# A change to a kernel

A Trainium2 kernel in Tile for eight cores. Each change is traced through the code before it is run; then its result is given, and at the end why.

## The inputs

From the reference program:

~~~python
kernel_name = 'mk_seq_preln_d1_jaxref_r8_ee266e'
~~~

The reference program's inputs, by name, type and shape, before any split over the cores:

~~~text
L0_attn_x: bfloat16 [16, 256, 256]
L0_attn_w_q_down: bfloat16 [192, 256]
L0_attn_q_norm_w: bfloat16 [192]
L0_attn_w_q_nope: bfloat16 [2048, 192]
L0_attn_w_q_rope: bfloat16 [1024, 192]
L0_attn_w_kv_down: bfloat16 [64, 256]
L0_attn_kv_norm_w: bfloat16 [64]
L0_attn_w_k_nope: bfloat16 [2048, 64]
L0_attn_w_v_up: bfloat16 [2048, 64]
L0_attn_w_k_rope: bfloat16 [64, 256]
L0_attn_w_o: bfloat16 [256, 2048]
L0_ffn_up_kernel: bfloat16 [256, 1024]
L0_ffn_up_bias: bfloat16 [1024]
L0_ffn_down_kernel: bfloat16 [1024, 256]
L0_ffn_down_bias: bfloat16 [256]
~~~

## The kernel

This version passes the check below.

~~~python
import numpy as np
import ml_dtypes
import concourse.bass as bass
import concourse.tile as tile
from concourse import mybir
from concourse.kernels.custom_comms.mesh import tile_mesh_allgather_device
ALL = ("core_a", "core_b", "hbm")
GROUPS = [list(range(8))]
F32 = mybir.dt.float32
BF = mybir.dt.bfloat16
I32 = mybir.dt.int32
U16 = mybir.dt.uint16
AF = mybir.ActivationFunctionType
OP = mybir.AluOpType
AX = mybir.AxisListType
SHIFT = 55.0
SCALE = 192.0 ** -0.5
def input_shard_spec():
    return {
        "L0_attn_x": (ALL, None, None),
        "L0_attn_w_v_up": (ALL, None),
        "L0_attn_w_o": (None, ALL),
        "L0_ffn_up_kernel": (None, ALL),
        "L0_ffn_down_kernel": (ALL, None),
    }
def _tables():
    inv = 1.0 / 10000.0 ** (np.arange(0, 64, 2, dtype=np.float32) / 64.0)
    fr = np.arange(256, dtype=np.float32)[:, None] * inv[None, :]
    cos, sin = np.cos(fr), np.sin(fr)
    q = np.stack([np.tile(cos.T, (4, 1)), np.tile(sin.T, (4, 1))], axis=1)
    k = np.stack([cos.reshape(2, 128, 32), sin.reshape(2, 128, 32)], axis=0)
    k = k.transpose(2, 1, 0, 3)
    k = np.ascontiguousarray(k).astype(np.float32).reshape(128, 128)
    first = np.concatenate([np.eye(128).astype(ml_dtypes.bfloat16).view(np.float32), k], axis=1)
    return np.ascontiguousarray(first), q.astype(ml_dtypes.bfloat16)
def kernel(tc, ins, outs):
    nc = tc.nc
    out = outs[0]
    x = ins["L0_attn_x"]
    cst_np, qtab_np = _tables()
    cst_d = nc.inline_tensor(cst_np, name="cst")
    qtab_d = nc.inline_tensor(qtab_np, name="qtab")
    with (
        tc.sbuf_pool(name="const", bufs=1) as cp,
        tc.sbuf_pool(name="work", bufs=2) as wk,
        tc.psum_pool(name="ps_s", bufs=2) as ps_s,
        tc.psum_pool(name="ps_o", bufs=2) as ps_o,
        tc.psum_pool(name="ps_m", bufs=2) as ps_m,
    ):
        def C(shape, dt, name):
            return cp.tile(shape, dt, name=name)
        def psm(shape, dt, name):
            return ps_m.tile(shape, dt, name=name, tag="m")
        cst = C([128, 192], F32, "cst")
        ident = cst[:, 0:64].bitcast(BF)
        ktab = cst[:, 64:192].rearrange("p (t c d) -> p t c d", t=2, c=2)
        x_sb = C([128, 4, 256], BF, "x_sb")
        natq = C([96, 2, 256], BF, "natq")
        natk = C([128, 256], BF, "natk")
        wq = C([128, 8, 2, 192], BF, "wq")
        wk_ = C([128, 8, 2, 64], BF, "wk_")
        wr = C([128, 8, 192], BF, "wr")
        qtab = C([128, 2, 256], BF, "qtab_sb")
        nw = C([128, 256], BF, "nw")
        upb = C([8, 128], BF, "upb")
        upw = C([128, 2, 128], BF, "upw")
        dnw = C([128, 256], BF, "dnw")
        wv = C([128, 2, 64], BF, "wv")
        wo = C([128, 2, 256], BF, "wo")
        dbias = C([128, 256], BF, "dbias")
        def row(name, n):
            return ins[name][:].rearrange("(a b) -> a b", a=1).broadcast_to([128, n])
        xr = x[:, :, :].rearrange("b (s p) h -> p (b s) h", p=128)
        nc.sync.dma_start(out=x_sb[:, 0:2, :], in_=xr[:, 0:2, :])
        nc.scalar.dma_start(out=cst[:], in_=cst_d[:, :])
        nc.sync.dma_start(out=natq[:], in_=ins["L0_attn_w_q_down"][:, :].rearrange("(a p) h -> p a h", p=96))
        nc.sync.dma_start(out=natk[0:64, :], in_=ins["L0_attn_w_kv_down"][:, :])
        nc.sync.dma_start(out=natk[64:128, :], in_=ins["L0_attn_w_k_rope"][:, :])
        nc.sync.dma_start(out=x_sb[:, 2:4, :], in_=xr[:, 2:4, :])
        nc.sync.dma_start(out=wr[:], in_=ins["L0_attn_w_q_rope"][:, :].rearrange("(r j) q -> r j q", j=8))
        nc.sync.dma_start(out=nw[:, 0:192], in_=row("L0_attn_q_norm_w", 192))
        nc.sync.dma_start(out=nw[:, 192:256], in_=row("L0_attn_kv_norm_w", 64))
        nc.sync.dma_start(out=wq[:], in_=ins["L0_attn_w_q_nope"][:, :].rearrange("(h p e) q -> p h e q", p=128, e=2))
        nc.sync.dma_start(out=wk_[:], in_=ins["L0_attn_w_k_nope"][:, :].rearrange("(h p e) q -> p h e q", p=128, e=2))
        nc.sync.dma_start(out=qtab[:], in_=qtab_d[:, :, :])
        nc.sync.dma_start(out=upw[:], in_=ins["L0_ffn_up_kernel"][:, :].rearrange("(k p) f -> p k f", p=128))
        nc.sync.dma_start(out=dnw[:], in_=ins["L0_ffn_down_kernel"][:, :])
        nc.sync.dma_start(out=wo[:], in_=ins["L0_attn_w_o"][:, :].rearrange("(k p) v -> p k v", p=128))
        nc.sync.dma_start(out=wv[:], in_=ins["L0_attn_w_v_up"][:, :].rearrange("(h v) l -> v h l", v=128))
        nc.sync.dma_start(out=upb[:], in_=ins["L0_ffn_up_bias"][:].rearrange("(a b) -> a b", a=8))
        nc.sync.dma_start(out=dbias[:], in_=row("L0_ffn_down_bias", 256))
        nshift = C([128, 1], F32, "nshift")
        nc.vector.memset(nshift[:], -SHIFT)
        nhalf = C([128, 4], F32, "nhalf")
        nc.gpsimd.memset(nhalf[:], -0.5)
        kt_tok = C([128, 4, 129], BF, "kt_tok")
        nc.gpsimd.memset(kt_tok[:, :, 128:129], 1.0)
        def rsqrt_cols(dst, src, n, eps):
            nc.gpsimd.tensor_scalar(dst, src, eps, None, op0=OP.add)
            nc.gpsimd.tensor_tensor(dst, dst, nhalf[:, 0:n], op=OP.pow)
        st = C([128, 4, 6], F32, "st")
        mv = C([128, 4, 2], F32, "mv")
        rs1 = C([128, 4], F32, "rs1")
        xn = C([128, 4, 256], BF, "xn")
        xnT = C([128, 2, 512], BF, "xnT")
        cqT0 = C([128, 512], BF, "cqT0")
        cqT1 = C([64, 512], BF, "cqT1")
        Kp = C([128, 512], BF, "Kp")
        ss = C([128, 4, 2], F32, "ss")
        rr = C([128, 4, 2], F32, "rr")
        wT = C([128, 2, 320], BF, "wT")
        junk = C([128, 192], BF, "junk")
        def ln1(b):
            for t in (2 * b, 2 * b + 1):
                nc.vector.bn_stats(st[:, t, :], x_sb[:, t, :])
                nc.vector.bn_aggr(mv[:, t, :], st[:, t, :])
            rsqrt_cols(rs1[:, 2 * b:2 * b + 2], mv[:, 2 * b:2 * b + 2, 1], 2, 1e-5)
            for t in (2 * b, 2 * b + 1):
                nc.vector.tensor_scalar(xn[:, t, :], x_sb[:, t, :], mv[:, t, 0:1], rs1[:, t:t + 1], op0=OP.subtract, op1=OP.mult)
        ln1(0)
        for kk in range(2):
            p = psm([128, 320], BF, "wTp")
            cs = slice(kk * 128, kk * 128 + 128)
            for a in range(2):
                nc.tensor.transpose(p[:, a * 96:a * 96 + 96], natq[:, a, cs], ident[0:96, 0:96])
            nc.tensor.transpose(p[:, 192:320], natk[:, cs], ident)
            nc.scalar.copy(wT[:, kk, :], p[:])
        ln1(1)
        R0 = C([128, 2, 16, 4, 8], BF, "R0")
        R1 = C([64, 2, 16, 4, 8], BF, "R1")
        def rope_weights():
            pb = ps_s.tile([128, 2, 8, 128], BF, name="pb", tag="s")
            for j in range(8):
                nc.tensor.transpose(pb[:, 0, j, :], wr[:, j, 0:128], ident)
            for j in range(8):
                nc.tensor.transpose(pb[0:64, 1, j, :], wr[:, j, 128:192], ident)
            s0 = pb[:, 0, :, :].rearrange("p j (h a d) -> p a h d j", h=16, a=2)
            s1 = pb[0:64, 1, :, :].rearrange("p j (h a d) -> p a h d j", h=16, a=2)
            nc.scalar.copy(R0[:, 0], s0[:, 0])
            nc.scalar.copy(R0[:, 1], s0[:, 1])
            nc.scalar.copy(R1[:, 0], s1[:, 0])
            nc.vector.tensor_copy(R1[:, 1], s1[:, 1])
        def proj(b):
            bs = slice(b * 256, b * 256 + 256)
            T = (2 * b, 2 * b + 1)
            p = psm([128, 2, 256], BF, "xnTp")
            for i, t in enumerate(T):
                for kk in range(2):
                    nc.tensor.transpose(p[:, kk, i * 128:i * 128 + 128], xn[:, t, kk * 128:kk * 128 + 128], ident)
            nc.scalar.copy(xnT[:, :, bs], p[:])
            pr = ps_s.tile([128, 2, 512], F32, name="pr", tag="s")
            for i, t in enumerate(T):
                for kk in range(2):
                    nc.tensor.matmul(pr[:, i, 0:320], lhsT=xnT[:, kk, t * 128:t * 128 + 128], rhs=wT[:, kk, :], start=(kk == 0), stop=(kk == 1))
            for i, t in enumerate(T):
                nc.scalar.activation(junk[:, 0:192], pr[:, i, 0:192], AF.Square, scale=192.0 ** -0.5, accum_out=ss[:, t, 0:1])
                nc.scalar.activation(junk[:, 0:64], pr[:, i, 192:256], AF.Square, scale=0.125, accum_out=ss[:, t, 1:2])
            s2 = ss[:, 2 * b:2 * b + 2, :].rearrange("p t c -> p (t c)")
            r2 = rr[:, 2 * b:2 * b + 2, :].rearrange("p t c -> p (t c)")
            rsqrt_cols(r2, s2, 4, 1e-6)
            m1 = wk.tile([128, 2, 2, 32], F32, name="m1")
            m2 = wk.tile([128, 2, 2, 32], F32, name="m2")
            for i in range(2):
                prk = pr[:, i, 256:320].rearrange("p (a d) -> p a d", a=2)
                cosb = ktab[:, i, 0:1, :].broadcast_to([128, 2, 32])
                sinb = ktab[:, i, 1:2, :].broadcast_to([128, 2, 32])
                nc.vector.tensor_tensor(m1[:, i], prk, cosb, op=OP.mult)
                nc.vector.tensor_tensor(m2[:, i], prk, sinb, op=OP.mult)
            kk_ = kt_tok[:, 2 * b:2 * b + 2, :]
            nc.gpsimd.tensor_tensor(kk_[:, :, 0:32], m1[:, :, 0, :], m2[:, :, 1, :], op=OP.subtract)
            nc.gpsimd.tensor_tensor(kk_[:, :, 32:64], m1[:, :, 1, :], m2[:, :, 0, :], op=OP.add)
            p2 = psm([128, 3, 256], BF, "p2")
            for i, t in enumerate(T):
                cq = wk.tile([128, 192], BF, name="cq")
                nc.vector.scalar_tensor_tensor(cq[:], pr[:, i, 0:192], rr[:, t, 0:1], nw[:, 0:192], op0=OP.mult, op1=OP.mult)
                nc.vector.scalar_tensor_tensor(kt_tok[:, t, 64:128], pr[:, i, 192:256], rr[:, t, 1:2], nw[:, 192:256], op0=OP.mult, op1=OP.mult)
                ts = slice(i * 128, i * 128 + 128)
                nc.tensor.transpose(p2[:, 0, ts], cq[:, 0:128], ident)
                nc.tensor.transpose(p2[0:64, 1, ts], cq[:, 128:192], ident)
                nc.tensor.transpose(p2[:, 2, ts], kt_tok[:, t, 0:128], ident)
            nc.vector.tensor_copy(cqT0[:, bs], p2[:, 0, :])
            nc.scalar.copy(cqT1[:, bs], p2[0:64, 1, :])
            nc.scalar.copy(Kp[:, bs], p2[:, 2, :])
        M0 = C([128, 1024], BF, "M0")
        M1 = C([64, 1024], BF, "M1")
        def absorbed_weights(which):
            M, n, qs = ((M0, 128, slice(0, 128)), (M1, 64, slice(128, 192)))[which]
            pa = ps_s.tile([128, 2, 512], F32, name="pa", tag="s")
            for J in range(8):
                for e in range(2):
                    for h2 in range(2):
                        ps = slice(64 * h2, 64 * h2 + 64)
                        nc.tensor.matmul(pa[0:n, h2, J * 64:J * 64 + 64], lhsT=wq[ps, J, e, qs], rhs=wk_[ps, J, e, :], start=(e == 0), stop=(e == 1))
            Mv = M[:].rearrange("p (j h l) -> p j h l", j=8, h=2)
            nc.scalar.copy(Mv[:, :, 0, :], pa[0:n, 0, :].rearrange("p (j l) -> p j l", j=8))
            nc.vector.tensor_copy(Mv[:, :, 1, :], pa[0:n, 1, :].rearrange("p (j l) -> p j l", j=8))
        Qps, abs_, t1s, t3s = [], [], [], []
        for b in range(2):
            Qps.append(C([128, 16, 256], BF, f"Qp{b}"))
            abs_.append(C([128, 2, 4, 256], BF, f"ab{b}"))
            t1s.append(C([128, 4, 256], BF, f"t1{b}"))
            t3s.append(C([128, 4, 256], BF, f"t3{b}"))
        def rope_mm(b, g):
            bs = slice(b * 256, b * 256 + 256)
            pr2 = psm([128, 2, 256], F32, "pr2")
            for a in range(2):
                l0 = R0[:, a, 4 * g:4 * g + 4].rearrange("p h d j -> p (h d j)")
                l1 = R1[:, a, 4 * g:4 * g + 4].rearrange("p h d j -> p (h d j)")
                nc.tensor.matmul(pr2[:, a, :], lhsT=l0, rhs=cqT0[:, bs], start=True, stop=False)
                nc.tensor.matmul(pr2[:, a, :], lhsT=l1, rhs=cqT1[:, bs], start=False, stop=True)
            nc.scalar.copy(abs_[b][:, :, g, :], pr2[:])
        def rope_rot(b, g2):
            gs = slice(2 * g2, 2 * g2 + 2)
            A, B = abs_[b][:, 0, gs, :], abs_[b][:, 1, gs, :]
            t1, t3 = t1s[b], t3s[b]
            cosb = qtab[:, 0:1, :].broadcast_to([128, 2, 256])
            sinb = qtab[:, 1:2, :].broadcast_to([128, 2, 256])
            t2 = wk.tile([128, 2, 256], BF, name="t2")
            t4 = wk.tile([128, 2, 256], BF, name="t4")
            nc.vector.tensor_tensor(t1[:, gs], A, cosb, op=OP.mult)
            nc.vector.tensor_tensor(t2[:], B, sinb, op=OP.mult)
            nc.vector.tensor_tensor(t1[:, gs], t1[:, gs], t2[:], op=OP.subtract)
            nc.vector.tensor_tensor(t3[:, gs], B, cosb, op=OP.mult)
            nc.vector.tensor_tensor(t4[:], A, sinb, op=OP.mult)
            nc.vector.tensor_tensor(t3[:, gs], t3[:, gs], t4[:], op=OP.add)
            Qv = Qps[b][:].rearrange("p (g h) q -> p g h q", h=4)
            for h4 in range(4):
                ps = slice(32 * h4, 32 * h4 + 32)
                nc.sync.dma_start(out=Qv[0:32, gs, h4, :], in_=t1[ps, gs, :])
                nc.sync.dma_start(out=Qv[32:64, gs, h4, :], in_=t3[ps, gs, :])
        def latent(b, jj):
            bs = slice(b * 256, b * 256 + 256)
            Q2 = Qps[b][:].rearrange("p (j e) q -> p j e q", e=2)
            pl = psm([128, 2, 256], F32, "pl")
            for j in range(2):
                J = jj * 2 + j
                nc.tensor.matmul(pl[:, j, :], lhsT=M0[:, J * 128:J * 128 + 128], rhs=cqT0[:, bs], start=True, stop=False)
                nc.tensor.matmul(pl[:, j, :], lhsT=M1[:, J * 128:J * 128 + 128], rhs=cqT1[:, bs], start=False, stop=True)
            nc.scalar.copy(Q2[64:128, 2 * jj:2 * jj + 2, 0, :], pl[0:64, :, :])
            nc.vector.tensor_copy(Q2[64:128, 2 * jj:2 * jj + 2, 1, :], pl[64:128, :, :])
        proj(0)
        rope_weights()
        for g in range(2):
            rope_mm(0, g)
        rope_rot(0, 0)
        for g in range(2, 4):
            rope_mm(0, g)
        rope_rot(0, 1)
        for hh in range(2):
            absorbed_weights(hh)
        for jj in range(4):
            latent(0, jj)
        proj(1)
        vps = psm([128, 8], BF, "vps")
        nc.tensor.transpose(vps[:], upb[:], ident[0:8, 0:8])
        vcol = C([128, 8], F32, "vcol")
        nc.vector.tensor_copy(vcol[:], vps[:])
        pack = C([128, 768], BF, "pack")
        pall = C([128, 8, 768], BF, "pall")
        pq = psm([128, 4, 128], BF, "pq")
        for kk in range(2):
            nc.tensor.transpose(pq[:, kk, :], upw[:, kk, :], ident)
            nc.tensor.transpose(pq[:, 2 + kk, :], dnw[:, kk * 128:kk * 128 + 128], ident)
        wt_ = C([128, 16, 32], BF, "wt_")
        nc.scalar.copy(wt_[:].rearrange("p a b -> p (a b)"), pq[:].rearrange("p a b -> p (a b)"))
        qa = C([128, 16, 32], BF, "qa")
        wa = C([128, 16, 32], BF, "wa")
        nc.vector.tensor_scalar(
            wa[:].rearrange("p a b -> p (a b)").bitcast(U16), wt_[:].rearrange("p a b -> p (a b)").bitcast(U16),
            0x7FFF, None, op0=OP.bitwise_and,
        )
        amax = C([128, 16], F32, "amax")
        nc.vector.tensor_reduce(amax[:], wa[:], axis=AX.X, op=OP.max)
        nc.vector.tensor_scalar(amax[:], amax[:], 1e-30, None, op0=OP.max)
        p2e = C([128, 16], F32, "p2e")
        nc.vector.tensor_scalar(p2e[:].bitcast(I32), amax[:].bitcast(I32), 0x7F800000, None, op0=OP.bitwise_and)
        scl = C([128, 16], F32, "scl")
        nc.vector.tensor_scalar(scl[:], p2e[:], 0.25, None, op0=OP.mult)
        isc = C([128, 16], F32, "isc")
        nc.vector.reciprocal(isc[:], scl[:])
        QE = nc.gpsimd
        QE.tensor_tensor(qa[:], wa[:], isc[:].unsqueeze(2).broadcast_to([128, 16, 32]), op=OP.mult)
        qf = qa[:].rearrange("p a b -> p (a b)")
        g1 = C([128, 512], BF, "g1")
        g2_ = C([128, 512], BF, "g2")
        g3 = C([128, 512], BF, "g3")
        nc.vector.tensor_scalar(g1[:], qf, 0.25, 0.5, op0=OP.is_ge, op1=OP.mult)
        for m, s in ((0.75, 0.5), (1.25, 0.5), (1.75, 0.5), (2.5, 1.0), (3.5, 1.0), (5.0, 2.0)):
            gg = wk.tile([128, 512], BF, name="gg")
            nc.vector.tensor_scalar(gg[:], qf, m, s, op0=OP.is_ge, op1=OP.mult)
            QE.tensor_tensor(g1[:], g1[:], gg[:], op=OP.add)
        g4 = C([128, 16, 32], BF, "g4")
        QE.tensor_tensor(g4[:], g1[:].rearrange("p (a b) -> p a b", a=16), scl[:].unsqueeze(2).broadcast_to([128, 16, 32]), op=OP.mult)
        g5 = C([128, 4, 128], BF, "g5")
        nc.vector.scalar_tensor_tensor(
            g5[:].rearrange("p a b -> p (a b)").bitcast(U16),
            wt_[:].rearrange("p a b -> p (a b)").bitcast(U16),
            0x8000,
            g4[:].rearrange("p a b -> p (a b)").bitcast(U16),
            op0=OP.bitwise_and,
            op1=OP.bitwise_or,
        )
        pw = psm([128, 2, 256], BF, "pw")
        for h in range(2):
            for kk in range(2):
                nc.tensor.transpose(pw[:, h, kk * 128:kk * 128 + 128], wo[:, kk, h * 128:h * 128 + 128], ident)
        woT = C([128, 2, 256], BF, "woT")
        nc.vector.tensor_copy(woT[:], pw[:])
        pn = psm([128, 256], F32, "pn")
        nc.tensor.matmul(pn[0:64, :], lhsT=wv[:, 0, :], rhs=woT[:, 0, :], start=True, stop=True)
        nc.tensor.matmul(pn[64:128, :], lhsT=wv[:, 1, :], rhs=woT[:, 1, :], start=True, stop=True)
        nc.vector.tensor_copy(pack[:, 512:768], pn[:])
        pz = psm([128, 4, 128], BF, "pz")
        for kk in range(4):
            nc.tensor.transpose(pz[:, kk, :], g5[:, kk, :], ident)
        nc.vector.tensor_copy(pack[:, 0:512], pz[:].rearrange("p a b -> p (a b)"))
        tile_mesh_allgather_device(tc, pall[:], pack[:], "R p f -> S p R f", replica_groups=GROUPS)
        rl = C([128, 2, 4, 2, 4], F32, "rl")
        x2 = C([128, 4, 256], F32, "x2")
        xn2 = C([128, 4, 256], BF, "xn2")
        xn2T = C([128, 2, 512], BF, "xn2T")
        y = C([128, 4, 256], BF, "y")
        last_exp = [None]
        def attend(b, g, OT):
            Qp = Qps[b]
            P = wk.tile([128, 2, 4, 256], BF, name="P", bufs=3)
            for kt in range(2):
                sc = ps_s.tile([128, 4, 256], F32, name="sc", tag="s")
                for i in range(2):
                    nc.tensor.matmul(
                        sc[:, 2 * i:2 * i + 2, :].rearrange("p a q -> p (a q)"),
                        lhsT=Kp[:, b * 256 + kt * 128:b * 256 + kt * 128 + 128],
                        rhs=Qp[:, 4 * g + 2 * i:4 * g + 2 * i + 2, :].rearrange("p a q -> p (a q)"),
                        start=True, stop=True,
                    )
                last_exp[0] = nc.scalar.activation(P[:, kt, :, :], sc[:], AF.Exp, bias=nshift[:], scale=SCALE)
            On = wk.tile([128, 2, 4, 64], BF, name="On")
            for qt in range(2):
                o = ps_o.tile([128, 4, 65], F32, name="o", tag="o")
                for h in range(4):
                    for kt in range(2):
                        nc.tensor.matmul(
                            o[:, h, :], lhsT=P[:, kt, h, qt * 128:qt * 128 + 128],
                            rhs=kt_tok[:, 2 * b + kt, 64:129], start=(kt == 0), stop=(kt == 1),
                        )
                r = rl[:, b, g, qt, :]
                nc.vector.reciprocal(r, o[:, :, 64])
                nc.vector.tensor_tensor(On[:, qt, :, :], o[:, :, 0:64], r.unsqueeze(2).broadcast_to([128, 4, 64]), op=OP.mult)
            pt = psm([128, 2, 2, 128], BF, "pt")
            for j in range(2):
                for qt in range(2):
                    nc.tensor.transpose(pt[:, j, qt, :], On[:, qt, 2 * j:2 * j + 2, :].rearrange("p h l -> p (h l)"), ident)
            nc.vector.tensor_copy(OT[:, 2 * g:2 * g + 2, :], pt[:].rearrange("p j a q -> p j (a q)"))
        st2 = C([128, 4, 6], F32, "st2")
        mv2 = C([128, 4, 2], F32, "mv2")
        rs2 = C([128, 4], F32, "rs2")
        def oproj(b, OT):
            T = (2 * b, 2 * b + 1)
            po = psm([128, 2, 256], F32, "po")
            for qt in range(2):
                for j in range(8):
                    nc.tensor.matmul(po[:, qt, :], lhsT=OT[:, j, qt * 128:qt * 128 + 128], rhs=pall[:, j, 512:768], start=(j == 0), stop=(j == 7))
            for qt, t in enumerate(T):
                nc.vector.tensor_tensor(x2[:, t, :], po[:, qt, :], x_sb[:, t, :], op=OP.add)
                nc.vector.bn_stats(st2[:, t, :], x2[:, t, :])
                nc.vector.bn_aggr(mv2[:, t, :], st2[:, t, :])
            rsqrt_cols(rs2[:, 2 * b:2 * b + 2], mv2[:, 2 * b:2 * b + 2, 1], 2, 1e-5)
            p = psm([128, 2, 256], BF, "xnTp2")
            for qt, t in enumerate(T):
                nc.vector.tensor_scalar(xn2[:, t, :], x2[:, t, :], mv2[:, t, 0:1], rs2[:, t:t + 1], op0=OP.subtract, op1=OP.mult)
                for kk in range(2):
                    nc.tensor.transpose(p[:, kk, qt * 128:qt * 128 + 128], xn2[:, t, kk * 128:kk * 128 + 128], ident)
            nc.vector.tensor_copy(xn2T[:, :, b * 256:b * 256 + 256], p[:])
            for t in T:
                nc.gpsimd.tensor_tensor(x2[:, t, :], x2[:, t, :], dbias[:], op=OP.add)
        def ffn(b):
            bs = slice(b * 256, b * 256 + 256)
            hT = wk.tile([128, 8, 256], BF, name="hT")
            for f2 in range(4):
                pu = psm([128, 2, 256], F32, "pu")
                for i in range(2):
                    f = 2 * f2 + i
                    for kk in range(2):
                        nc.tensor.matmul(pu[:, i, :], lhsT=pall[:, f, kk * 128:kk * 128 + 128], rhs=xn2T[:, kk, bs], start=(kk == 0), stop=(kk == 1))
                with tc.issue_after(last_exp[0].ins):
                    for i in range(2):
                        f = 2 * f2 + i
                        nc.scalar.activation(hT[:, f, :], pu[:, i, :], AF.Gelu_apprx_tanh, bias=vcol[:, f:f + 1], scale=1.0)
            for qt in range(2):
                t = 2 * b + qt
                pd = ps_o.tile([128, 256], F32, name="pd", tag="o")
                for f in range(8):
                    nc.tensor.matmul(pd[:], lhsT=hT[:, f, qt * 128:qt * 128 + 128], rhs=pall[:, f, 256:512], start=(f == 0), stop=(f == 7))
                nc.vector.tensor_tensor(y[:, t, :], pd[:], x2[:, t, :], op=OP.add)
        OT0 = C([128, 8, 256], BF, "OT0")
        OT1 = C([128, 8, 256], BF, "OT1")
        for g in range(4):
            attend(0, g, OT0)
            rope_mm(1, g)
            if g % 2:
                rope_rot(1, g // 2)
            latent(1, g)
        for g in range(4):
            attend(1, g, OT1)
            if g == 1:
                oproj(0, OT0)
        ffn(0)
        oproj(1, OT1)
        ffn(1)
        yall = C([128, 8, 1024], BF, "yall")
        tile_mesh_allgather_device(tc, yall[:], y[:].rearrange("p t h -> p (t h)"), "R p f -> S p R f", replica_groups=GROUPS)
        for r in range(8):
            eng = nc.sync if r % 2 else nc.scalar
            eng.dma_start(
                out=out[2 * r:2 * r + 2, :, :].rearrange("b (s p) h -> p (b s) h", p=128),
                in_=yall[:, r, :].rearrange("p (t h) -> p t h", t=4),
            )
~~~

## The check

Each version is built for the chip and then run in the instruction-level simulator with its race detector on. The run must end, and the outputs must be finite and agree with the reference within bounds. A version can fail by a data race, a semaphore race, a deadlock, NaN or inf, wrong values, a read of memory that it has not written, or a refusal by the build. The simulator fills memory that was never written with NaN and refuses most reads of bytes that still belong to an earlier tile. Tile gives a tile its slot at its first write; tiles of one tag take their slots in the order in which the code first writes them, while other ready work may be reordered; a deadlock over slots is found when the kernel is built. The race detector takes semaphore waits and drains, with what follows from them, as order. Queue order serves between TensorE's matmuls and transposes, except in the row-tile case below; on another engine it does not order a compute instruction's write after an earlier compute instruction's read, whatever the distance. It also counts as data races, when nothing orders them, two engines on one PSUM bank and 32-partition quadrant, reads included; two matmuls from different row tiles of one tiling mode into one bank and quadrant; and two Pool instructions in which different Q7 cores both read or both write the same 16 partitions, the cores being counted from each operand's start partition. A wait on an engine's compute instruction covers its earlier compute instructions. Most reads of SBUF or PSUM bytes last written under another tensor's name are refused, padding included.

## Change 1, to the kernel above

~~~diff
--- before.py
+++ after.py
@@ -80,31 +80,39 @@
         nc.sync.dma_start(out=wr[:], in_=ins["L0_attn_w_q_rope"][:, :].rearrange("(r j) q -> r j q", j=8))
         nc.sync.dma_start(out=nw[:, 0:192], in_=row("L0_attn_q_norm_w", 192))
         nc.sync.dma_start(out=nw[:, 192:256], in_=row("L0_attn_kv_norm_w", 64))
-        nc.sync.dma_start(out=wq[:], in_=ins["L0_attn_w_q_nope"][:, :].rearrange("(h p e) q -> p h e q", p=128, e=2))
-        nc.sync.dma_start(out=wk_[:], in_=ins["L0_attn_w_k_nope"][:, :].rearrange("(h p e) q -> p h e q", p=128, e=2))
         nc.sync.dma_start(out=qtab[:], in_=qtab_d[:, :, :])
         nc.sync.dma_start(out=upw[:], in_=ins["L0_ffn_up_kernel"][:, :].rearrange("(k p) f -> p k f", p=128))
         nc.sync.dma_start(out=dnw[:], in_=ins["L0_ffn_down_kernel"][:, :])
+        nc.sync.dma_start(out=wq[:], in_=ins["L0_attn_w_q_nope"][:, :].rearrange("(h p e) q -> p h e q", p=128, e=2))
+        nc.sync.dma_start(out=wk_[:], in_=ins["L0_attn_w_k_nope"][:, :].rearrange("(h p e) q -> p h e q", p=128, e=2))
         nc.sync.dma_start(out=wo[:], in_=ins["L0_attn_w_o"][:, :].rearrange("(k p) v -> p k v", p=128))
         nc.sync.dma_start(out=wv[:], in_=ins["L0_attn_w_v_up"][:, :].rearrange("(h v) l -> v h l", v=128))
         nc.sync.dma_start(out=upb[:], in_=ins["L0_ffn_up_bias"][:].rearrange("(a b) -> a b", a=8))
         nc.sync.dma_start(out=dbias[:], in_=row("L0_ffn_down_bias", 256))
         nshift = C([128, 1], F32, "nshift")
         nc.vector.memset(nshift[:], -SHIFT)
+        eps5 = C([128, 1], F32, "eps5")
+        nc.vector.memset(eps5[:], 1e-5)
+        eps6 = C([128, 1], F32, "eps6")
+        nc.vector.memset(eps6[:], 1e-6)
         nhalf = C([128, 4], F32, "nhalf")
         nc.gpsimd.memset(nhalf[:], -0.5)
+        nc.scalar.preload_act_table_set("natural_log_exp_and_others")
         kt_tok = C([128, 4, 129], BF, "kt_tok")
         nc.gpsimd.memset(kt_tok[:, :, 128:129], 1.0)
         def rsqrt_cols(dst, src, n, eps):
             nc.gpsimd.tensor_scalar(dst, src, eps, None, op0=OP.add)
             nc.gpsimd.tensor_tensor(dst, dst, nhalf[:, 0:n], op=OP.pow)
+        def rsqrt_act(dst, src, n, eps):
+            lt = wk.tile([128, n], F32, name="lt")
+            nc.scalar.activation(lt[:], src, AF.Ln, bias=(eps5 if eps == 1e-5 else eps6)[:], scale=1.0)
+            nc.scalar.activation(dst, lt[:], AF.Exp, scale=-0.5)
         st = C([128, 4, 6], F32, "st")
         mv = C([128, 4, 2], F32, "mv")
         rs1 = C([128, 4], F32, "rs1")
         xn = C([128, 4, 256], BF, "xn")
         xnT = C([128, 2, 512], BF, "xnT")
-        cqT0 = C([128, 512], BF, "cqT0")
-        cqT1 = C([64, 512], BF, "cqT1")
+        cqT = C([96, 2, 512], BF, "cqT")
         Kp = C([128, 512], BF, "Kp")
         ss = C([128, 4, 2], F32, "ss")
         rr = C([128, 4, 2], F32, "rr")
@@ -114,32 +122,27 @@
             for t in (2 * b, 2 * b + 1):
                 nc.vector.bn_stats(st[:, t, :], x_sb[:, t, :])
                 nc.vector.bn_aggr(mv[:, t, :], st[:, t, :])
-            rsqrt_cols(rs1[:, 2 * b:2 * b + 2], mv[:, 2 * b:2 * b + 2, 1], 2, 1e-5)
+            rsqrt_act(rs1[:, 2 * b:2 * b + 2], mv[:, 2 * b:2 * b + 2, 1], 2, 1e-5)
             for t in (2 * b, 2 * b + 1):
                 nc.vector.tensor_scalar(xn[:, t, :], x_sb[:, t, :], mv[:, t, 0:1], rs1[:, t:t + 1], op0=OP.subtract, op1=OP.mult)
         ln1(0)
         for kk in range(2):
-            p = psm([128, 320], BF, "wTp")
+            p = ps_o.tile([128, 320], BF, name="wTp", tag="o")
             cs = slice(kk * 128, kk * 128 + 128)
             for a in range(2):
                 nc.tensor.transpose(p[:, a * 96:a * 96 + 96], natq[:, a, cs], ident[0:96, 0:96])
             nc.tensor.transpose(p[:, 192:320], natk[:, cs], ident)
             nc.scalar.copy(wT[:, kk, :], p[:])
         ln1(1)
-        R0 = C([128, 2, 16, 4, 8], BF, "R0")
-        R1 = C([64, 2, 16, 4, 8], BF, "R1")
+        R = C([96, 2, 2, 16, 4, 8], BF, "R")
         def rope_weights():
-            pb = ps_s.tile([128, 2, 8, 128], BF, name="pb", tag="s")
-            for j in range(8):
-                nc.tensor.transpose(pb[:, 0, j, :], wr[:, j, 0:128], ident)
-            for j in range(8):
-                nc.tensor.transpose(pb[0:64, 1, j, :], wr[:, j, 128:192], ident)
-            s0 = pb[:, 0, :, :].rearrange("p j (h a d) -> p a h d j", h=16, a=2)
-            s1 = pb[0:64, 1, :, :].rearrange("p j (h a d) -> p a h d j", h=16, a=2)
-            nc.scalar.copy(R0[:, 0], s0[:, 0])
-            nc.scalar.copy(R0[:, 1], s0[:, 1])
-            nc.scalar.copy(R1[:, 0], s1[:, 0])
-            nc.vector.tensor_copy(R1[:, 1], s1[:, 1])
+            for c in range(2):
+                pb = ps_o.tile([96, 8, 128], BF, name="pb", tag="o")
+                for j in range(8):
+                    nc.tensor.transpose(pb[:, j, :], wr[:, j, c * 96:c * 96 + 96], ident)
+                sv = pb[:].rearrange("p j (h a d) -> p a h d j", h=16, a=2)
+                nc.scalar.copy(R[:, c, 0], sv[:, 0])
+                nc.vector.tensor_copy(R[:, c, 1], sv[:, 1])
         def proj(b):
             bs = slice(b * 256, b * 256 + 256)
             T = (2 * b, 2 * b + 1)
@@ -157,7 +160,7 @@
                 nc.scalar.activation(junk[:, 0:64], pr[:, i, 192:256], AF.Square, scale=0.125, accum_out=ss[:, t, 1:2])
             s2 = ss[:, 2 * b:2 * b + 2, :].rearrange("p t c -> p (t c)")
             r2 = rr[:, 2 * b:2 * b + 2, :].rearrange("p t c -> p (t c)")
-            rsqrt_cols(r2, s2, 4, 1e-6)
+            rsqrt_act(r2, s2, 4, 1e-6)
             m1 = wk.tile([128, 2, 2, 32], F32, name="m1")
             m2 = wk.tile([128, 2, 2, 32], F32, name="m2")
             for i in range(2):
@@ -175,40 +178,35 @@
                 nc.vector.scalar_tensor_tensor(cq[:], pr[:, i, 0:192], rr[:, t, 0:1], nw[:, 0:192], op0=OP.mult, op1=OP.mult)
                 nc.vector.scalar_tensor_tensor(kt_tok[:, t, 64:128], pr[:, i, 192:256], rr[:, t, 1:2], nw[:, 192:256], op0=OP.mult, op1=OP.mult)
                 ts = slice(i * 128, i * 128 + 128)
-                nc.tensor.transpose(p2[:, 0, ts], cq[:, 0:128], ident)
-                nc.tensor.transpose(p2[0:64, 1, ts], cq[:, 128:192], ident)
+                nc.tensor.transpose(p2[0:96, 0, ts], cq[:, 0:96], ident)
+                nc.tensor.transpose(p2[0:96, 1, ts], cq[:, 96:192], ident)
                 nc.tensor.transpose(p2[:, 2, ts], kt_tok[:, t, 0:128], ident)
-            nc.vector.tensor_copy(cqT0[:, bs], p2[:, 0, :])
-            nc.scalar.copy(cqT1[:, bs], p2[0:64, 1, :])
+            nc.vector.tensor_copy(cqT[:, :, bs], p2[0:96, 0:2, :])
             nc.scalar.copy(Kp[:, bs], p2[:, 2, :])
-        M0 = C([128, 1024], BF, "M0")
-        M1 = C([64, 1024], BF, "M1")
-        def absorbed_weights(which):
-            M, n, qs = ((M0, 128, slice(0, 128)), (M1, 64, slice(128, 192)))[which]
-            pa = ps_s.tile([128, 2, 512], F32, name="pa", tag="s")
+        M = C([96, 2, 1024], BF, "M")
+        def absorbed_weights(c):
+            pa = ps_s.tile([96, 2, 512], F32, name="pa", tag="s")
             for J in range(8):
                 for e in range(2):
                     for h2 in range(2):
                         ps = slice(64 * h2, 64 * h2 + 64)
-                        nc.tensor.matmul(pa[0:n, h2, J * 64:J * 64 + 64], lhsT=wq[ps, J, e, qs], rhs=wk_[ps, J, e, :], start=(e == 0), stop=(e == 1))
-            Mv = M[:].rearrange("p (j h l) -> p j h l", j=8, h=2)
-            nc.scalar.copy(Mv[:, :, 0, :], pa[0:n, 0, :].rearrange("p (j l) -> p j l", j=8))
-            nc.vector.tensor_copy(Mv[:, :, 1, :], pa[0:n, 1, :].rearrange("p (j l) -> p j l", j=8))
+                        nc.tensor.matmul(pa[:, h2, J * 64:J * 64 + 64], lhsT=wq[ps, J, e, c * 96:c * 96 + 96], rhs=wk_[ps, J, e, :], start=(e == 0), stop=(e == 1))
+            Mv = M[:, c, :].rearrange("p (j h l) -> p j h l", j=8, h=2)
+            nc.scalar.copy(Mv[:, :, 0, :], pa[:, 0, :].rearrange("p (j l) -> p j l", j=8))
+            nc.vector.tensor_copy(Mv[:, :, 1, :], pa[:, 1, :].rearrange("p (j l) -> p j l", j=8))
         Qps, abs_, t1s, t3s = [], [], [], []
         for b in range(2):
-            Qps.append(C([128, 16, 256], BF, f"Qp{b}"))
+            Qps.append(C([128, 4, 4, 256], BF, f"Qp{b}"))
             abs_.append(C([128, 2, 4, 256], BF, f"ab{b}"))
             t1s.append(C([128, 4, 256], BF, f"t1{b}"))
             t3s.append(C([128, 4, 256], BF, f"t3{b}"))
-        def rope_mm(b, g):
+        def rope_mm(b, g, dst):
             bs = slice(b * 256, b * 256 + 256)
-            pr2 = psm([128, 2, 256], F32, "pr2")
             for a in range(2):
-                l0 = R0[:, a, 4 * g:4 * g + 4].rearrange("p h d j -> p (h d j)")
-                l1 = R1[:, a, 4 * g:4 * g + 4].rearrange("p h d j -> p (h d j)")
-                nc.tensor.matmul(pr2[:, a, :], lhsT=l0, rhs=cqT0[:, bs], start=True, stop=False)
-                nc.tensor.matmul(pr2[:, a, :], lhsT=l1, rhs=cqT1[:, bs], start=False, stop=True)
-            nc.scalar.copy(abs_[b][:, :, g, :], pr2[:])
+                for c in range(2):
+                    l = R[:, c, a, 4 * g:4 * g + 4].rearrange("p h d j -> p (h d j)")
+                    nc.tensor.matmul(dst[:, a, :], lhsT=l, rhs=cqT[:, c, bs], start=(c == 0), stop=(c == 1))
+            nc.scalar.copy(abs_[b][:, :, g, :], dst)
         def rope_rot(b, g2):
             gs = slice(2 * g2, 2 * g2 + 2)
             A, B = abs_[b][:, 0, gs, :], abs_[b][:, 1, gs, :]
@@ -217,47 +215,55 @@
             sinb = qtab[:, 1:2, :].broadcast_to([128, 2, 256])
             t2 = wk.tile([128, 2, 256], BF, name="t2")
             t4 = wk.tile([128, 2, 256], BF, name="t4")
+            Q = Qps[b]
             nc.vector.tensor_tensor(t1[:, gs], A, cosb, op=OP.mult)
             nc.vector.tensor_tensor(t2[:], B, sinb, op=OP.mult)
-            nc.vector.tensor_tensor(t1[:, gs], t1[:, gs], t2[:], op=OP.subtract)
             nc.vector.tensor_tensor(t3[:, gs], B, cosb, op=OP.mult)
             nc.vector.tensor_tensor(t4[:], A, sinb, op=OP.mult)
-            nc.vector.tensor_tensor(t3[:, gs], t3[:, gs], t4[:], op=OP.add)
-            Qv = Qps[b][:].rearrange("p (g h) q -> p g h q", h=4)
-            for h4 in range(4):
-                ps = slice(32 * h4, 32 * h4 + 32)
-                nc.sync.dma_start(out=Qv[0:32, gs, h4, :], in_=t1[ps, gs, :])
-                nc.sync.dma_start(out=Qv[32:64, gs, h4, :], in_=t3[ps, gs, :])
-        def latent(b, jj):
+            if b == 0:
+                for h4 in range(4):
+                    ps = slice(32 * h4, 32 * h4 + 32)
+                    eng = nc.gpsimd if h4 == 3 else nc.vector
+                    eng.tensor_tensor(Q[0:32, h4, gs, :], t1[ps, gs], t2[ps], op=OP.subtract)
+                    eng.tensor_tensor(Q[32:64, h4, gs, :], t3[ps, gs], t4[ps], op=OP.add)
+            else:
+                nc.vector.tensor_tensor(t1[:, gs], t1[:, gs], t2[:], op=OP.subtract)
+                nc.vector.tensor_tensor(t3[:, gs], t3[:, gs], t4[:], op=OP.add)
+                if g2 == 1:
+                    for h4 in range(4):
+                        ps = slice(32 * h4, 32 * h4 + 32)
+                        nc.sync.dma_start(out=Q[0:32, h4], in_=t1[ps])
+                        nc.sync.dma_start(out=Q[32:64, h4], in_=t3[ps])
+        def latent(b, jj, dst):
             bs = slice(b * 256, b * 256 + 256)
-            Q2 = Qps[b][:].rearrange("p (j e) q -> p j e q", e=2)
-            pl = psm([128, 2, 256], F32, "pl")
             for j in range(2):
                 J = jj * 2 + j
-                nc.tensor.matmul(pl[:, j, :], lhsT=M0[:, J * 128:J * 128 + 128], rhs=cqT0[:, bs], start=True, stop=False)
-                nc.tensor.matmul(pl[:, j, :], lhsT=M1[:, J * 128:J * 128 + 128], rhs=cqT1[:, bs], start=False, stop=True)
-            nc.scalar.copy(Q2[64:128, 2 * jj:2 * jj + 2, 0, :], pl[0:64, :, :])
-            nc.vector.tensor_copy(Q2[64:128, 2 * jj:2 * jj + 2, 1, :], pl[64:128, :, :])
+                for c in range(2):
+                    nc.tensor.matmul(dst[:, j, :], lhsT=M[:, c, J * 128:J * 128 + 128], rhs=cqT[:, c, bs], start=(c == 0), stop=(c == 1))
+            Q2 = Qps[b][:, :, jj, :].rearrange("p (j e) q -> p e j q", e=2)
+            nc.scalar.copy(Q2[64:128, 0], dst[0:64])
+            nc.vector.tensor_copy(Q2[64:128, 1], dst[64:128])
         proj(0)
         rope_weights()
-        for g in range(2):
-            rope_mm(0, g)
-        rope_rot(0, 0)
-        for g in range(2, 4):
-            rope_mm(0, g)
-        rope_rot(0, 1)
-        for hh in range(2):
-            absorbed_weights(hh)
-        for jj in range(4):
-            latent(0, jj)
+        for g2 in range(2):
+            pr2 = ps_s.tile([128, 2, 2, 256], F32, name="pr2", tag="s")
+            for i in range(2):
+                rope_mm(0, 2 * g2 + i, pr2[:, i])
+            rope_rot(0, g2)
         proj(1)
-        vps = psm([128, 8], BF, "vps")
+        for c in range(2):
+            absorbed_weights(c)
+        for j2 in range(2):
+            pl2 = ps_s.tile([128, 2, 2, 256], F32, name="pl2", tag="s")
+            for i in range(2):
+                latent(0, 2 * j2 + i, pl2[:, i])
+        vps = ps_o.tile([128, 8], BF, name="vps", tag="o")
         nc.tensor.transpose(vps[:], upb[:], ident[0:8, 0:8])
         vcol = C([128, 8], F32, "vcol")
         nc.vector.tensor_copy(vcol[:], vps[:])
         pack = C([128, 768], BF, "pack")
         pall = C([128, 8, 768], BF, "pall")
-        pq = psm([128, 4, 128], BF, "pq")
+        pq = ps_o.tile([128, 4, 128], BF, name="pq", tag="o")
         for kk in range(2):
             nc.tensor.transpose(pq[:, kk, :], upw[:, kk, :], ident)
             nc.tensor.transpose(pq[:, 2 + kk, :], dnw[:, kk * 128:kk * 128 + 128], ident)
@@ -278,39 +284,36 @@
         nc.vector.tensor_scalar(scl[:], p2e[:], 0.25, None, op0=OP.mult)
         isc = C([128, 16], F32, "isc")
         nc.vector.reciprocal(isc[:], scl[:])
-        QE = nc.gpsimd
-        QE.tensor_tensor(qa[:], wa[:], isc[:].unsqueeze(2).broadcast_to([128, 16, 32]), op=OP.mult)
+        nc.vector.tensor_tensor(qa[:], wa[:], isc[:].unsqueeze(2).broadcast_to([128, 16, 32]), op=OP.mult)
         qf = qa[:].rearrange("p a b -> p (a b)")
-        g1 = C([128, 512], BF, "g1")
-        g2_ = C([128, 512], BF, "g2")
-        g3 = C([128, 512], BF, "g3")
-        nc.vector.tensor_scalar(g1[:], qf, 0.25, 0.5, op0=OP.is_ge, op1=OP.mult)
-        for m, s in ((0.75, 0.5), (1.25, 0.5), (1.75, 0.5), (2.5, 1.0), (3.5, 1.0), (5.0, 2.0)):
-            gg = wk.tile([128, 512], BF, name="gg")
-            nc.vector.tensor_scalar(gg[:], qf, m, s, op0=OP.is_ge, op1=OP.mult)
-            QE.tensor_tensor(g1[:], g1[:], gg[:], op=OP.add)
+        hi = C([128, 512], BF, "hi")
+        lo = C([128, 512], BF, "lo")
+        lo2 = C([128, 512], BF, "lo2")
+        nc.vector.tensor_scalar(hi[:], qf, 1.0, None, op0=OP.max)
+        nc.vector.tensor_scalar(hi[:].bitcast(U16), hi[:].bitcast(U16), 0x20, None, op0=OP.add)
+        nc.vector.tensor_scalar(hi[:].bitcast(U16), hi[:].bitcast(U16), 0xFFC0, None, op0=OP.bitwise_and)
+        nc.vector.tensor_scalar(hi[:], hi[:], 6.0, -1.0, op0=OP.min, op1=OP.add)
+        nc.vector.tensor_scalar(lo[:], qf, 0.25, 0.5, op0=OP.is_ge, op1=OP.mult)
+        nc.vector.tensor_scalar(lo2[:], qf, 0.75, 0.5, op0=OP.is_ge, op1=OP.mult)
+        nc.vector.tensor_tensor(lo[:], lo[:], lo2[:], op=OP.add)
+        nc.vector.tensor_tensor(hi[:], hi[:], lo[:], op=OP.add)
         g4 = C([128, 16, 32], BF, "g4")
-        QE.tensor_tensor(g4[:], g1[:].rearrange("p (a b) -> p a b", a=16), scl[:].unsqueeze(2).broadcast_to([128, 16, 32]), op=OP.mult)
+        nc.vector.tensor_tensor(g4[:], hi[:].rearrange("p (a b) -> p a b", a=16), scl[:].unsqueeze(2).broadcast_to([128, 16, 32]), op=OP.mult)
         g5 = C([128, 4, 128], BF, "g5")
-        nc.vector.scalar_tensor_tensor(
-            g5[:].rearrange("p a b -> p (a b)").bitcast(U16),
-            wt_[:].rearrange("p a b -> p (a b)").bitcast(U16),
-            0x8000,
-            g4[:].rearrange("p a b -> p (a b)").bitcast(U16),
-            op0=OP.bitwise_and,
-            op1=OP.bitwise_or,
-        )
-        pw = psm([128, 2, 256], BF, "pw")
+        g5f = g5[:].rearrange("p a b -> p (a b)").bitcast(U16)
+        nc.vector.tensor_scalar(g5f, wt_[:].rearrange("p a b -> p (a b)").bitcast(U16), 0x8000, None, op0=OP.bitwise_and)
+        nc.vector.tensor_tensor(g5f, g5f, g4[:].rearrange("p a b -> p (a b)").bitcast(U16), op=OP.bitwise_or)
+        pw = ps_o.tile([128, 2, 256], BF, name="pw", tag="o")
         for h in range(2):
             for kk in range(2):
                 nc.tensor.transpose(pw[:, h, kk * 128:kk * 128 + 128], wo[:, kk, h * 128:h * 128 + 128], ident)
         woT = C([128, 2, 256], BF, "woT")
         nc.vector.tensor_copy(woT[:], pw[:])
-        pn = psm([128, 256], F32, "pn")
+        pn = ps_o.tile([128, 256], F32, name="pn", tag="o")
         nc.tensor.matmul(pn[0:64, :], lhsT=wv[:, 0, :], rhs=woT[:, 0, :], start=True, stop=True)
         nc.tensor.matmul(pn[64:128, :], lhsT=wv[:, 1, :], rhs=woT[:, 1, :], start=True, stop=True)
         nc.vector.tensor_copy(pack[:, 512:768], pn[:])
-        pz = psm([128, 4, 128], BF, "pz")
+        pz = ps_o.tile([128, 4, 128], BF, name="pz", tag="o")
         for kk in range(4):
             nc.tensor.transpose(pz[:, kk, :], g5[:, kk, :], ident)
         nc.vector.tensor_copy(pack[:, 0:512], pz[:].rearrange("p a b -> p (a b)"))
@@ -321,36 +324,38 @@
         xn2T = C([128, 2, 512], BF, "xn2T")
         y = C([128, 4, 256], BF, "y")
         last_exp = [None]
-        def attend(b, g, OT):
+        def attend(b, grp, OT):
+            g2, hp = grp // 2, grp % 2
             Qp = Qps[b]
-            P = wk.tile([128, 2, 4, 256], BF, name="P", bufs=3)
+            P = wk.tile([128, 2, 2, 2, 256], BF, name="P", bufs=3)
             for kt in range(2):
-                sc = ps_s.tile([128, 4, 256], F32, name="sc", tag="s")
+                sc = ps_s.tile([128, 2, 512], F32, name="sc", tag="s")
                 for i in range(2):
                     nc.tensor.matmul(
-                        sc[:, 2 * i:2 * i + 2, :].rearrange("p a q -> p (a q)"),
-                        lhsT=Kp[:, b * 256 + kt * 128:b * 256 + kt * 128 + 128],
-                        rhs=Qp[:, 4 * g + 2 * i:4 * g + 2 * i + 2, :].rearrange("p a q -> p (a q)"),
+                        sc[:, i, :], lhsT=Kp[:, b * 256 + kt * 128:b * 256 + kt * 128 + 128],
+                        rhs=Qp[:, 2 * hp + i, 2 * g2:2 * g2 + 2, :].rearrange("p g q -> p (g q)"),
                         start=True, stop=True,
                     )
-                last_exp[0] = nc.scalar.activation(P[:, kt, :, :], sc[:], AF.Exp, bias=nshift[:], scale=SCALE)
+                last_exp[0] = nc.scalar.activation(P[:, kt].rearrange("p h g q -> p (h g q)"), sc[:].rearrange("p h q -> p (h q)"), AF.Exp, bias=nshift[:], scale=SCALE)
             On = wk.tile([128, 2, 4, 64], BF, name="On")
             for qt in range(2):
                 o = ps_o.tile([128, 4, 65], F32, name="o", tag="o")
-                for h in range(4):
-                    for kt in range(2):
-                        nc.tensor.matmul(
-                            o[:, h, :], lhsT=P[:, kt, h, qt * 128:qt * 128 + 128],
-                            rhs=kt_tok[:, 2 * b + kt, 64:129], start=(kt == 0), stop=(kt == 1),
-                        )
-                r = rl[:, b, g, qt, :]
+                for gi in range(2):
+                    for hi_ in range(2):
+                        for kt in range(2):
+                            nc.tensor.matmul(
+                                o[:, 2 * gi + hi_, :], lhsT=P[:, kt, hi_, gi, qt * 128:qt * 128 + 128],
+                                rhs=kt_tok[:, 2 * b + kt, 64:129], start=(kt == 0), stop=(kt == 1),
+                            )
+                r = rl[:, b, grp, qt, :]
                 nc.vector.reciprocal(r, o[:, :, 64])
                 nc.vector.tensor_tensor(On[:, qt, :, :], o[:, :, 0:64], r.unsqueeze(2).broadcast_to([128, 4, 64]), op=OP.mult)
             pt = psm([128, 2, 2, 128], BF, "pt")
-            for j in range(2):
+            for gi in range(2):
                 for qt in range(2):
-                    nc.tensor.transpose(pt[:, j, qt, :], On[:, qt, 2 * j:2 * j + 2, :].rearrange("p h l -> p (h l)"), ident)
-            nc.vector.tensor_copy(OT[:, 2 * g:2 * g + 2, :], pt[:].rearrange("p j a q -> p j (a q)"))
+                    nc.tensor.transpose(pt[:, gi, qt, :], On[:, qt, 2 * gi:2 * gi + 2, :].rearrange("p h l -> p (h l)"), ident)
+            OTv = OT[:].rearrange("p (g h) q -> p g h q", h=2)
+            nc.vector.tensor_copy(OTv[:, 2 * g2:2 * g2 + 2, hp, :], pt[:].rearrange("p j a q -> p j (a q)"))
         st2 = C([128, 4, 6], F32, "st2")
         mv2 = C([128, 4, 2], F32, "mv2")
         rs2 = C([128, 4], F32, "rs2")
@@ -396,10 +401,13 @@
         OT1 = C([128, 8, 256], BF, "OT1")
         for g in range(4):
             attend(0, g, OT0)
-            rope_mm(1, g)
-            if g % 2:
-                rope_rot(1, g // 2)
-            latent(1, g)
+            for k in range(2):
+                if g < 2:
+                    rope_mm(1, 2 * g + k, psm([128, 2, 256], F32, "pr2")[:])
+                else:
+                    latent(1, 2 * g + k - 4, psm([128, 2, 256], F32, "pl")[:])
+            if g < 2:
+                rope_rot(1, g)
         for g in range(4):
             attend(1, g, OT1)
             if g == 1:
~~~

### Trace

1. Hunks in order.
 - The `wq`/`wk_` loads move later. `eps5`, `eps6`, `preload_act_table_set` and `rsqrt_act` (tag `lt`) are added. `cqT0`/`cqT1` become `cqT` [96,2,512].
 - `ln1` uses `rsqrt_act`. `wTp` moves to `ps_o`. `R0`/`R1` become `R`, and `pb` is [96,8,128] BF in `ps_o`.
 - `proj` uses `rsqrt_act`, and its `p2` is split 96/96. `M` is [96,2,1024], with `pa` in `ps_s`.
 - `Qps` becomes [128,4,4,256]. `rope_mm` and `latent` take `dst`. `rope_rot` for b=0 writes Q directly on VectorE and GpSimd.
 - The main sequence is reordered, with `pr2` and `pl2` in `ps_s`. Five tiles go to `ps_o`.
 - The quantizer moves to VectorE with integer rounding. `attend` is re-indexed, and the last loop does two `rope_mm` or two `latent` calls per trip.

2. PSUM space. `ps_s` slots are at most 2·512·4 = 4096 B, so two slots take 4 banks. `ps_o` tiles are at most 2048 B (`pb` is 8·128·2 = 2048), so 2 banks. `ps_m` takes 2 banks. The total is 8 of 8, so it fits.

3. The 96/96 split. Chunk c covers q rows 96c to 96c+95 in `cq[:, 0:96]`/`cq[:, 96:192]`, `wr[:, j, c * 96:c * 96 + 96]` and `wq[ps, J, e, c * 96:c * 96 + 96]`. The contraction over c with `start=(c == 0), stop=(c == 1)` covers 192 rows. `p2[0:96, 0:2, :]` is written by the transposes before it is copied.

4. Accumulation groups. In `pa`, bank h2 receives e=0 (start) then e=1 for each J before the next J, so no group is open across a start. The two row halves (`ps` at 0 and 64) write different banks, because `pa[:, h2]` is 2048 B, so there is no row-tile clash. In `pr2[:, i]` the group for a=0 ends before a=1 starts. The same order holds in `latent` over j and in `o`.

5. Does the head order survive? `rope_mm` g leaves head 4g+h4 at partitions 32·h4, and Q is indexed [h4, g]. `latent` jj gives J=2jj+j, head 2J+e = 4jj+(2j+e), so h4=2j+e and g=jj; `"p (j e) q -> p e j q"` agrees. `attend` with grp=3 has g2=1, hp=1: heads h4=2,3 for g=2,3. `On` index 2·gi+hi pairs heads 4g+2 and 4g+3, pair index 2g+1, which is `OTv[:, 2:4, 1, :]`. `oproj` reads j in that order.

6. Last loop. For g=0,1 `rope_mm` runs 0..3 and `rope_rot(1, g)` follows. At g2=1 the DMAs copy all four groups, [32,4,256] on both sides, with both halves of `t1`/`t3` written. For g=2,3 `latent` gets 2g+k-4 = 0..3. All of Q for b=1 is written before `attend(1, 0)`.

7. Quantizer. With q≥1 in bf16, adding 0x20 and masking 0xFFC0 keeps one mantissa bit, rounding half up. 1.25 (0x3FA0) gives 0x3FC0 = 1.5; 2.5 gives 3; 5.0 gives 6; 7.9 gives 8, cut to 6. Subtracting 1 and adding `lo` (0, 0.5 or 1) equals the old sum at every threshold. The uint16 sums stay below 2^24, where the Trainium skill's vector page says VectorE integer arithmetic is exact.

8. `rsqrt_act`. exp(-0.5·ln(v+eps)) is the same function. `lt` of widths 2 and 4 shares slots sized to the larger. `eps5` and `eps6` are memset before use. The skill lists the set holding both exp and ln. Whether `preload_act_table_set` has further conditions is not shown.

9. VectorE in `rope_rot(0, ...)`. `t1[ps]` and `t2[ps]` start in the same quadrant, so no instruction has two SBUF inputs in different quadrants. The output at 0 or 32 may differ from the inputs. This closes for VectorE.

10. GpSimd in `rope_rot(0, ...)`: `eng = nc.gpsimd if h4 == 3 else nc.vector`. For h4=3, `ps` is 96:128. Counted from each operand's start, cores 0 and 1 read partitions 96-111 and 112-127. The subtract writes 0-31, and the add writes 32-63 with cores 0 and 1. The operands are SBUF, so GpSimd can access them. Do other Pool instructions touch those partitions with other cores?

11. They do. In `proj`, `nc.gpsimd.tensor_tensor(kk_[:, :, 0:32], m1[...], m2[...])` starts at partition 0 over 128: cores 2 and 3 write 32-63, and cores 6 and 7 read 96-127. The check counts two Pool instructions as a race when different cores both read or both write the same 16 partitions, unless a wait or a drain orders them. The Trainium skill's GPSIMD page says consecutive Pool instructions are no barrier between the cores.

12. Is `proj(0)` ordered before `rope_rot(0, 0)`? The `kk_` results feed `nc.tensor.transpose(p2[:, 2, ts], kt_tok[:, t, 0:128], ident)`. The `cqT` copy reads the same bank of `p2`, so same-bank serialization puts it behind those transposes. `rope_mm` follows `cqT`, and the Pool ops follow `abs_` and the VectorE products. This pair is ordered.

13. Is `rope_rot(0, 1)` ordered against `proj(1)`? The code now runs `proj(1)` right after it. The `kk_` ops for b=1 wait on VectorE's `m1`/`m2`. Those need `pr`, `ktab` and slots of `wk`. `pr` of b=1 is the fourth tile of tag `s` and takes the slot of the first `pr2`, freed by ScalarE copies. `m1`/`m2` take their second slots, with no earlier reader. `rsqrt_act` removed the Pool step from the statistics.

14. Does VectorE wait for the Pool add on the way? Its share of `rope_rot(0, 1)` writes h4=0..2, disjoint from Pool's h4=3. `t2`/`t4` have two buffers, both first uses in b=0. No VectorE, ScalarE or TensorE step before `kk_` of b=1 reads Q; the first such reader is `attend(0, 0)`. So no wait links the Pool add writing `Q[32:64, 3, 2:4]` to the `kk_` subtract. Only queue order remains, and cores 0/1 against 2/3 write 32-63 while cores 0/1 against 6/7 read 96-127.

15. Could reordering remove it? If `kk_` of b=1 came first, the rope Pool ops would need a VectorE wait that covers a step behind those `kk_` ops, which the written order does not suggest. The bytes themselves are disjoint, so the finding rests on the check's wording about partitions and on the builder adding no wait of its own for this pair.

16. Weighing. Arithmetic, indexing, PSUM and initialisation close. The one fault met is the Pool pair of steps 10 to 14: a GpSimd instruction that starts at partition 96 and writes at 32, beside full-height Pool work with no wait between. The forecast is a data race; a pass would need the builder to order Pool instructions of shifted partitions itself.

Verdict before the run: it fails with a data race (chance of passing: 36 in 100).

### Result

The version passed the check.

## Why change 1 passed

A near version was refused by the build:

~~~text
ValueError: I-284: neuron-cc cannot compile the DMA traced at kernel.py:258. Its destination access pattern on Qp0_194 is [[1024, 4], [4096, 32], [1, 512]] ([step, count] in elements, after Bass reshaped it to match the other side), starting at element 0. Dim 0 has a step of 1024, but dim 0 on SB visits partitions, which are 4096 elements apart in this tensor. To stay inside one partition, make that partition dim 0 with a count of 1 and put the steps in later dims, for example tile[p : p + 1, :].rearrange("o (a b) -> o a b", b=...). To visit several partitions, step a multiple of 4096 elements, or issue one DMA for each step of dim 0.
~~~

From that version to this one (the hunks that bear on the fault; one other is left out):

~~~diff
--- before.py
+++ after.py
@@ -216,16 +216,23 @@
             t2 = wk.tile([128, 2, 256], BF, name="t2")
             t4 = wk.tile([128, 2, 256], BF, name="t4")
+            Q = Qps[b]
             nc.vector.tensor_tensor(t1[:, gs], A, cosb, op=OP.mult)
             nc.vector.tensor_tensor(t2[:], B, sinb, op=OP.mult)
-            nc.vector.tensor_tensor(t1[:, gs], t1[:, gs], t2[:], op=OP.subtract)
             nc.vector.tensor_tensor(t3[:, gs], B, cosb, op=OP.mult)
             nc.vector.tensor_tensor(t4[:], A, sinb, op=OP.mult)
-            nc.vector.tensor_tensor(t3[:, gs], t3[:, gs], t4[:], op=OP.add)
-            Q = Qps[b]
-            for a, t in ((0, t1), (1, t3)):
-                nc.sync.dma_start(
-                    out=Q[32 * a:32 * a + 32, :, gs, :].rearrange("d h g q -> h d (g q)"),
-                    in_=t[:, gs, :].rearrange("p g q -> p (g q)"),
-                )
+            if b == 0:
+                for h4 in range(4):
+                    ps = slice(32 * h4, 32 * h4 + 32)
+                    eng = nc.gpsimd if h4 == 3 else nc.vector
+                    eng.tensor_tensor(Q[0:32, h4, gs, :], t1[ps, gs], t2[ps], op=OP.subtract)
+                    eng.tensor_tensor(Q[32:64, h4, gs, :], t3[ps, gs], t4[ps], op=OP.add)
+            else:
+                nc.vector.tensor_tensor(t1[:, gs], t1[:, gs], t2[:], op=OP.subtract)
+                nc.vector.tensor_tensor(t3[:, gs], t3[:, gs], t4[:], op=OP.add)
+                if g2 == 1:
+                    for h4 in range(4):
+                        ps = slice(32 * h4, 32 * h4 + 32)
+                        nc.sync.dma_start(out=Q[0:32, h4], in_=t1[ps])
+                        nc.sync.dma_start(out=Q[32:64, h4], in_=t3[ps])
         def latent(b, jj, dst):
             bs = slice(b * 256, b * 256 + 256)
~~~

The place most easily broken is the copy of rotated rows into `Qps`, because the `h4` part of the head number sits on source partitions but in the free dimension of the destination.

`Q` is `[128, 4, 4, 256]`, so a partition row is 4096 elements and the block of one `h4` (four heads of 256, one per `g`) is 1024. The near version's `rearrange("d h g q -> h d (g q)")` put `h`, the `h4` index, first: the message's `[[1024, 4], [4096, 32], [1, 512]]`, a dim 0 that steps 1024 within a row.

This version keeps the partition first. For b=1, `out=Q[0:32, h4], in_=t1[ps]` is one DMA per `h4` and half, 32 partitions by 1024 elements on both sides. For b=0 no DMA remains: VectorE and GpSimd write `Q[0:32, h4, gs, :]` and `Q[32:64, h4, gs, :]` directly.

The deciding rule is in the message, and the Trainium skill's SBUF and DMA pages agree: partitions come from dim 0 alone.

The other risk is the GpSimd work for `h4 == 3`, which starts at partition 96. The run reported no race with the `kk_` operations of `proj(1)`. The printed lines show no cross-engine chain between them, so a wait placed by the builder is the likely protection; the run does not display it.

On a chip. No chip run of this version is shown, and a pass in the simulator leaves that open.

The trace in hindsight. Step 14 found no data chain through another engine between the Pool add `Q[32:64, 3, 2:4]` and the later `kk_` subtract, then concluded "So no wait links" the two and "Only queue order remains". Those conclusions do not follow, and the run, which reported no race, speaks against them. They assumed the builder adds no Pool-to-Pool wait for instructions whose cores meet on the same partitions. Step 15 named this assumption without testing it, and step 16 still ranked the pair as the expected fault. The kernel text contains no hand-written compute semaphore: every wait in it comes from the builder, so the absence of a data chain through other engines could not show the absence of a wait. At most the step supported a possible race.

Step 6 checked the new DMAs only for shape and coverage. It did not check that dim 0 steps whole partitions, though `Q[0:32, h4]` and `t1[ps]` show it at once. The counts in steps 2, 4, 5, 7 and 13 hold on recount.

To carry over. When a change moves heads between partitions and the free dimension, check that dim 0 of each SBUF side of a DMA steps whole partition rows. When the builder places all compute waits, a missing chain in the source is not by itself a race between two Pool instructions.
